# ScalarE warm-up activation given its own destination tile in the AdaLN/FFN kernel's startup

A Trainium2 kernel in raw Bass, reviewed for correctness before it was run.

## The reference

~~~python
import numpy as np
import jax
import jax.numpy as jnp
def _softmax(x, axis=-1):
    return jax.nn.softmax(x, axis=axis)
def _gelu(x):
    return jax.nn.gelu(x, approximate=True)
def _silu(x):
    return jax.nn.silu(x)
def _sigmoid(x):
    return jax.nn.sigmoid(x)
def _layernorm(x, axis=-1, eps=1e-05):
    m = jnp.mean(x, axis=axis, keepdims=True)
    v = jnp.var(x, axis=axis, keepdims=True)
    return (x - m) / jnp.sqrt(v + eps)
def _scatter_add(tgt, idx, src, axis=0):
    return tgt.at[idx].add(src)
def _segment_sum(src, seg, n):
    return jax.ops.segment_sum(src, seg, n)
kernel_name = 'mk_adaln_ffn_d1_seqx_r8_feb0cd'
def setup_inputs(seed: int=0):
    np.random.seed(seed)
    _w = jnp.asarray
    def _rec_inputs():
        import jax
        import jax.numpy as jnp
        _rk = jax.random.key(seed)
        x = -0.0003929 + 0.9999 * jax.random.normal(jax.random.fold_in(_rk, 1), (64, 32, 512), jnp.float32)
        _lenS = 32 - jax.random.randint(jax.random.fold_in(_rk, 7), (64,), 0, max(1, 32 // 4) + 1, jnp.int32)
        _lenS2 = 32 - jax.random.randint(jax.random.fold_in(_rk, 8), (64,), 0, max(1, 32 // 4) + 1, jnp.int32)
        itok_B_8_3872 = jax.random.randint(jax.random.fold_in(_rk, 11), (64,), 8, 3873, jnp.int32)
        return (x, itok_B_8_3872)
    x, itok_B_8_3872 = _rec_inputs()
    def _L0_cond_setup():
        import math
        import jax, jax.numpy as jnp
        import numpy as np
        H, N, B, L = (32, 64, 16, 512)
        DT_MIN, DT_MAX = (0.001, 0.1)
        def _get_kernel(log_dt, C, log_A_real, A_imag, length):
            Cc = C[..., 0] + 1j * C[..., 1]
            dt = jnp.exp(log_dt)
            A = -jnp.exp(log_A_real) + 1j * A_imag
            dtA = A * dt[:, None]
            P = dtA[:, :, None] * jnp.arange(length, dtype=jnp.float32)
            Cs = Cc * (jnp.exp(dtA) - 1.0) / A
            K = 2.0 * jnp.einsum('hn,hnl->hl', Cs, jnp.exp(P)).real
            return K
        key = jax.random.key(seed)
        ks = jax.random.split(key, 6)
        u = jax.random.normal(ks[0], (B, H, L), dtype=jnp.float32)
        length = jax.random.randint(ks[1], (B,), 0, L)
        log_dt = jax.random.uniform(ks[2], (H,), dtype=jnp.float32) * (math.log(DT_MAX) - math.log(DT_MIN)) + math.log(DT_MIN)
        C = jax.random.normal(ks[3], (H, N, 2), dtype=jnp.float32)
        log_A_real = jnp.log(0.5 * jnp.ones((H, N), dtype=jnp.float32))
        A_imag = math.pi * jnp.broadcast_to(jnp.arange(N, dtype=jnp.float32), (H, N))
        D = jax.random.normal(ks[4], (H,), dtype=jnp.float32)
        return {'u': u, 'length': length, 'log_dt': log_dt, 'C': C, 'log_A_real': log_A_real, 'A_imag': A_imag, 'D': D}
    _L0_cond_all = _L0_cond_setup()
    _L0_cond_in = {k: v for k, v in _L0_cond_all.items() if k in ('log_dt', 'C', 'log_A_real', 'A_imag', 'D')}
    del _L0_cond_all
    def _L0_ffn_setup():
        import jax, jax.numpy as jnp
        import numpy as np
        import math
        SQRT7 = math.sqrt(7.0)
        EPS = 1e-05
        def int4_quant(x):
            beta = jnp.mean(jnp.abs(x), axis=-1, keepdims=True)
            x_q = jnp.clip(jnp.round(x * SQRT7 / (beta + EPS)), -8, 7)
            return x_q * (beta * SQRT7) / SQRT7
        def int8_quant(x):
            gamma = jnp.max(jnp.abs(x), axis=-1, keepdims=True)
            x_q = jnp.clip(jnp.round(x * 127.0 / (gamma + EPS)), -128, 127)
            return x_q * gamma / 127.0
        def bitlinear(x, w, scale):
            w_mean = jnp.mean(jnp.abs(w))
            w_q = jnp.clip(jnp.round(w / (w_mean + EPS)), -1.0, 1.0)
            w_eff = w_q * w_mean * scale
            return jnp.einsum('...i,oi->...o', x, w_eff)
        key = jax.random.key(seed)
        ks = jax.random.split(key, 4)
        H, I = (512, 1376)
        B, S = (2, 256)
        x = jax.random.normal(ks[0], (B, S, H), dtype=jnp.float32)
        w_gate = jax.random.uniform(ks[1], (I, H), jnp.float32, -1.0, 1.0) / np.sqrt(H)
        w_up = jax.random.uniform(ks[2], (I, H), jnp.float32, -1.0, 1.0) / np.sqrt(H)
        w_down = jax.random.uniform(ks[3], (H, I), jnp.float32, -1.0, 1.0) / np.sqrt(I)
        ones = jnp.ones((1,), jnp.float32)
        return {'x': x, 'w_gate': w_gate, 'w_up': w_up, 'w_down': w_down, 's_gate': ones, 's_up': ones, 's_down': ones}
    _L0_ffn_all = _L0_ffn_setup()
    _L0_ffn_in = {k: v for k, v in _L0_ffn_all.items() if k in ('w_gate', 'w_up', 'w_down', 's_gate', 's_up', 's_down')}
    del _L0_ffn_all
    return {'x': x, 'itok_B_8_3872': itok_B_8_3872, 'L0_cond_log_dt': _L0_cond_in['log_dt'], 'L0_cond_C': _L0_cond_in['C'], 'L0_cond_log_A_real': _L0_cond_in['log_A_real'], 'L0_cond_A_imag': _L0_cond_in['A_imag'], 'L0_cond_D': _L0_cond_in['D'], 'L0_ffn_w_gate': _L0_ffn_in['w_gate'], 'L0_ffn_w_up': _L0_ffn_in['w_up'], 'L0_ffn_w_down': _L0_ffn_in['w_down'], 'L0_ffn_s_gate': _L0_ffn_in['s_gate'], 'L0_ffn_s_up': _L0_ffn_in['s_up'], 'L0_ffn_s_down': _L0_ffn_in['s_down']}
def reference(x, itok_B_8_3872, L0_cond_log_dt, L0_cond_C, L0_cond_log_A_real, L0_cond_A_imag, L0_cond_D, L0_ffn_w_gate, L0_ffn_w_up, L0_ffn_w_down, L0_ffn_s_gate, L0_ffn_s_up, L0_ffn_s_down):
    import jax
    import jax.numpy as jnp
    def _L0_cond_ref(u, length, log_dt, C, log_A_real, A_imag, D):
        import math
        import jax, jax.numpy as jnp
        import numpy as np
        H, N, B, L = (32, 64, 16, 512)
        DT_MIN, DT_MAX = (0.001, 0.1)
        def _get_kernel(log_dt, C, log_A_real, A_imag, length):
            Cc = C[..., 0] + 1j * C[..., 1]
            dt = jnp.exp(log_dt)
            A = -jnp.exp(log_A_real) + 1j * A_imag
            dtA = A * dt[:, None]
            P = dtA[:, :, None] * jnp.arange(length, dtype=jnp.float32)
            Cs = Cc * (jnp.exp(dtA) - 1.0) / A
            K = 2.0 * jnp.einsum('hn,hnl->hl', Cs, jnp.exp(P)).real
            return K
        Bq, Hq, Lq = u.shape
        mask = (jnp.arange(Lq) < length[:, None]).astype(u.dtype)
        u_m = u * mask[:, None, :]
        kernel = _get_kernel(log_dt, C, log_A_real, A_imag, Lq)
        n = 2 * Lq
        k_f = jnp.fft.rfft(kernel, n=n)
        u_f = jnp.fft.rfft(u_m, n=n)
        y = jnp.fft.irfft(u_f * k_f, n=n)[..., :Lq]
        y = y + u_m * D[:, None]
        return y * mask[:, None, :]
    def _L0_ffn_ref(x, w_gate, w_up, w_down, s_gate, s_up, s_down):
        import jax, jax.numpy as jnp
        import numpy as np
        import math
        SQRT7 = math.sqrt(7.0)
        EPS = 1e-05
        def int4_quant(x):
            beta = jnp.mean(jnp.abs(x), axis=-1, keepdims=True)
            x_q = jnp.clip(jnp.round(x * SQRT7 / (beta + EPS)), -8, 7)
            return x_q * (beta * SQRT7) / SQRT7
        def int8_quant(x):
            gamma = jnp.max(jnp.abs(x), axis=-1, keepdims=True)
            x_q = jnp.clip(jnp.round(x * 127.0 / (gamma + EPS)), -128, 127)
            return x_q * gamma / 127.0
        def bitlinear(x, w, scale):
            w_mean = jnp.mean(jnp.abs(w))
            w_q = jnp.clip(jnp.round(w / (w_mean + EPS)), -1.0, 1.0)
            w_eff = w_q * w_mean * scale
            return jnp.einsum('...i,oi->...o', x, w_eff)
        xq = int4_quant(x)
        gate = bitlinear(xq, w_gate, s_gate)
        up = bitlinear(xq, w_up, s_up)
        gate = jnp.square(jax.nn.relu(gate))
        inter = int8_quant(up * gate)
        return bitlinear(inter, w_down, s_down)
    x = x + _L0_ffn_ref(_L0_cond_ref(x, itok_B_8_3872, L0_cond_log_dt, L0_cond_C, L0_cond_log_A_real, L0_cond_A_imag, L0_cond_D), L0_ffn_w_gate, L0_ffn_w_up, L0_ffn_w_down, L0_ffn_s_gate, L0_ffn_s_up, L0_ffn_s_down)
    return x
_drawn_inputs = setup_inputs
def setup_inputs(seed=0):
    import zlib
    import numpy as np
    out = dict(_drawn_inputs(seed))
    spreads = {'L0_cond_log_A_real': (-0.6931471824645996, 0.2)}
    factors = {}
    for name, (base, spread) in spreads.items():
        noise = np.random.default_rng([zlib.crc32(name.encode()), seed]).standard_normal(out[name].shape)
        drawn = base * np.exp(spread * noise) if base else spread * noise
        out[name] = jnp.asarray(drawn.astype(out[name].dtype))
    for name, factor in factors.items():
        out[name] = (out[name] * factor).astype(out[name].dtype)
    return out
~~~

## The kernel before

This version failed with a data race:

~~~text
RaceCondition: Single-core race (core 0)
WRITE(wsum) without proper synchronization with prior op WRITE(wsum) which is Activation instruction #6, but this WRITE is only synchronized with Activation instructions through #0.
Prior Instruction I-1063 : ACT Activation wait:S[dve_consts]>=1 out=[dt.float32@wsum_set:[[6, 128], [1, 1]]] in=[dt.float32@round_col_set:[[1, 128], [1, 1]], 0, 1, 0] func=ActivationFunctionType.Abs  update:S[act_warm]++1
Current Instruction I-1065 : ACT Activation wait:S[w_loaded00]>=16 out=[dt.bfloat16@int_gate_set:[[5632, 128], [1, 3072]], dt.float32@wsum_set:[[6, 128], [1, 1]]] in=[dt.float32@raw_gate_set:[[5632, 128], [1, 3072]], 0, 1, 0] func=ActivationFunctionType.Abs  update:S[w_summed]++1
~~~

Parts that the change does not touch are left out, as marked.

~~~python
from contextlib import ExitStack
import concourse.bass as bass
from concourse import mybir
P = 128
ALU = mybir.AluOpType
ACT = mybir.ActivationFunctionType
AX = mybir.AxisListType
BF16 = mybir.dt.bfloat16
F32 = mybir.dt.float32
I32 = mybir.dt.int32
I16 = mybir.dt.int16
ROUND = 1.5 * 2.0 ** 23
EPS = 1e-5
SQRT7 = 7.0 ** 0.5
LOG2E = 1.4426950408889634
LN2_HI, LN2_LO = 0.693145751953125, 1.42860677e-06
TWO_PI = (6.28125, 0.0019352436065673828, 6.3618434e-08)
HALF_PI = 1.5707963267948966
def adaln_ffn(nc, x, length, log_dt, C, log_A_real, A_imag, Dskip,
              w_gate, w_up, w_down, s_gate, s_up, s_down, out):
    B, H, L = x.shape
    N = log_A_real.shape[1]
    I = w_gate.shape[0]
    assert B * 2 == P and L == 4 * P and N * 2 == P and w_gate.shape[1] == L
    T = B * H // P
    KB = L // P
    IB = -(-I // P)
    IR = I - (IB - 1) * P
    HG = H // 2
    JB = 32
    JA = L // JB
    CH = [(0, 416), (416, 512), (928, I - 928)]
    NC = len(CH)
    IG = -(-IB // 2)
    SPLIT = 6
    IT_SPLIT = 6
    k_back = nc.dram_tensor("k_back", [H, L + P], F32, kind="Internal")
    with ExitStack() as ctx:
        def sb(name, shape, dt=F32):
            return ctx.enter_context(nc.sbuf_tensor(name, shape, dt))
        def psum(name):
            return ctx.enter_context(nc.psum_tensor(name, [P, 512], F32))
        def sem(name):
            return ctx.enter_context(nc.semaphore(name))
        gate_ps = [psum("gate_ps0"), psum("gate_ps1")]
        up_ps = [psum("up_ps0"), psum("up_ps1")]
        tr_act_ps = psum("tr_act_ps")
        tr_dve_ps = psum("tr_dve_ps")
        conv_ps = psum("conv_ps")
        down_ps = psum("down_ps")
        wt_ps = [up_ps[0], up_ps[1], gate_ps[0], gate_ps[1]]
        DOWN_ACT, DOWN_DVE = (0, 2, 4), (1, 3, 5)
        COPY_ACT, COPY_DVE = (5, 7, 9, 11), (0, 1, 2, 3, 4, 6, 8, 10)
        def down_bank(g):
            return conv_ps if g in DOWN_DVE else down_ps
        ident = sb("ident", [P, P])
        ident_bf = sb("ident_bf", [P, P], BF16)
        averaging = sb("averaging", [P, P])
        zeros = sb("zeros", [HG, P])
        round_col = sb("round_col", [P, 1])
        steps = sb("steps", [P, L])
        par_in = sb("par_in", [HG, 5, 2, N])
        c_in = sb("c_in", [HG, 2, N, 2])
        ldt_in = sb("ldt_in", [HG, 2])
        par = sb("par", [P, 5, HG])
        ex = sb("ex", [P, 2, HG])
        ek = sb("ek", [P, 2 * HG])
        er = sb("er", [P, 2 * HG])
        eq = sb("eq", [P, 2 * HG])
        ei = sb("ei", [P, 2 * HG], I32)
        es = sb("es", [P, 2 * HG], I32)
        em = sb("em", [P, 2 * HG])
        avec = sb("avec", [P, 2, HG])
        inv_a2 = sb("inv_a2", [P, 3, HG])
        dta = sb("dta", [P, 2, 2, HG])
        tk = sb("tk", [P, 2 * HG])
        tr = sb("tr", [P, 2 * HG])
        trig = sb("trig", [P, 2, 2 * HG])
        tz = sb("tz", [P, 2, 2 * HG])
        tq = sb("tq", [P, 2, 2 * HG])
        tw = sb("tw", [P, 2 * HG])
        cs = sb("cs", [P, 2, HG])
        c1 = sb("c1", [P, 2, HG])
        c2 = sb("c2", [P, 2, HG])
        f = sb("f", [P, 2, 2 * HG, JB + 1])
        ka = [sb(f"ka{g}", [P, HG, JA]) for g in range(2)]
        kb = [sb(f"kb{g}", [P, HG, JB]) for g in range(2)]
        d_tail = sb("d_tail", [3 * 32, HG, JB])
        k_sb = sb("k_sb", [3 * 32, HG, JB])
        raw = [sb("raw_gate", [P, IB, L]), sb("raw_up", [P, IB, L]), sb("raw_down", [P, KB, I])]
        w_int = [sb("int_gate", [P, IB, L], I16), sb("int_up", [P, IB, L], I16),
                 sb("int_down", [P, KB, I], I16)]
        w_bits = [t[:].bitcast(BF16) for t in w_int]
        gate_t = sb("gate_t", [P, KB, I], BF16)
        up_t = sb("up_t", [P, KB, I], BF16)
        down_t = sb("down_t", [P, IB, L], BF16)
        wsum = sb("wsum", [P, 3, 2])
        weps = sb("weps", [P, 3])
        winv = sb("winv", [P, 3])
        scl = sb("scl", [P, 3])
        wscale = sb("wscale", [P, 3])
        wscale_dn = sb("wscale_dn", [P, 1])
        len_i = sb("len_i", [P, 1], I32)
        lens = sb("lens", [P, 1])
        x_in = [sb(f"x_in{p}", [P, L]) for p in range(2)]
        x_res = [sb(f"x_res{p}", [P, L]) for p in range(2)]
        toep = [sb(f"toep{p}", [P, 2, L]) for p in range(2)]
        x_t = sb("x_t", [P, KB, P])
        y = sb("y", [P, L])
        y_r = sb("y_r", [P, L])
        ysum = [sb(f"ysum{p}", [P, 1]) for p in range(2)]
        ybe = sb("ybe", [P, 1])
        yinv = sb("yinv", [P, 1])
        yscale = sb("yscale", [P, 1])
        beta = [sb(f"beta{p}", [P, 1]) for p in range(2)]
        gu_scale = [sb(f"gu_scale{p}", [P, 2]) for p in range(2)]
        q_t = [sb(f"q_t{p}", [P, KB, P], BF16) for p in range(2)]
        g2 = [sb(f"g2_{p}", [P, 512]) for p in range(2)]
        inter = sb("inter", [P, I])
        imax = sb("imax", [P, NC])
        gamma = sb("gamma", [P, 1])
        gam127 = sb("gam127", [P, 1])
        iscale = sb("iscale", [P, 1])
        oscale = [sb(f"oscale{p}", [P, 1]) for p in range(2)]
        inter_q = sb("inter_q", [P, I], I16)
        i_t = sb("i_t", [P, IB, P], BF16)
        o_sb = [sb(f"o_sb{p}", [P, L]) for p in range(2)]
        y_low = y_r[:].bitcast(BF16)[:, ::2]
        pt = [inter[:, i * HG * JB // 2:(i + 1) * HG * JB // 2] for i in range(4)]
        steps_i = o_sb[0][:].bitcast(I32)
        par_loaded = sem("par_loaded")
        d_loaded = sem("d_loaded")
        act_warm = sem("act_warm")
        dve_summed = sem("dve_summed")
        rest_loaded = sem("rest_loaded")
        w_loaded = [[sem(f"w_loaded{m}{i}") for i in range(2)] for m in range(3)]
        x_loaded = [sem(f"x_loaded{p}") for p in range(2)]
        res_loaded = [sem(f"res_loaded{p}") for p in range(2)]
        toep_loaded = [sem(f"toep_loaded{p}") for p in range(2)]
        stored = [sem(f"stored{p}") for p in range(2)]
        k_zeroed = sem("k_zeroed")
        k_stored = [sem(f"k_stored{i}") for i in range(3)]
        pool_step = sem("pool_step")
        cs_inputs = sem("cs_inputs")
        cs_ready = sem("cs_ready")
        pool_consts = sem("pool_consts")
        dve_consts = sem("dve_consts")
        dve_step = sem("dve_step")
        zeros_ready = sem("zeros_ready")
        par_packed = sem("par_packed")
        ident_ready = sem("ident_ready")
        par_turned = sem("par_turned")
        par_copied = sem("par_copied")
        tables_ready = sem("tables_ready")
        k_summed = sem("k_summed")
        k_ready = sem("k_ready")
        w_summed = sem("w_summed")
        w_mean_ps = sem("w_mean_ps")
        winv_ready = sem("winv_ready")
        w_rounded = [[sem(f"w_rounded{m}{i}") for i in range(2)] for m in range(3)]
        w_turned = sem("w_turned")
        w_dve_copied = sem("w_dve_copied")
        w_act_copied = sem("w_act_copied")
        down_turned = sem("down_turned")
        down_act_copied = sem("down_act_copied")
        down_dve_copied = sem("down_dve_copied")
        xt_turned = sem("xt_turned")
        xt_copied = sem("xt_copied")
        conv_done = sem("conv_done")
        y_masked = sem("y_masked")
        y_summed = sem("y_summed")
        yscale_ready = sem("yscale_ready")
        y_rounded = sem("y_rounded")
        q_turned = sem("q_turned")
        q_copied = sem("q_copied")
        gu_done = sem("gu_done")
        relu_done = sem("relu_done")
        g2_ready = sem("g2_ready")
        inter_ready = sem("inter_ready")
        inter_quant = sem("inter_quant")
        last_quant = sem("last_quant")
        it_turned = sem("it_turned")
        it_act_copied = sem("it_act_copied")
        it_dve_copied = sem("it_dve_copied")
        down_done = sem("down_done")
        out_ready = sem("out_ready")
        def wait(eng, s, v):
            if not isinstance(v, int) or v > 0:
                eng.wait_ge(s, v)
        def weight_part(m, i):
            first, n = (SPLIT * P, I) if m == 2 else (SPLIT, IB)
            cut = slice(0, first) if i == 0 else slice(first, n)
            return (slice(None), slice(None), cut) if m == 2 else (slice(None), cut, slice(None))
        def in_dram(t, tile, half):
            return t[:, bass.ds(2 * tile + half, 1), :].rearrange("b h s -> b (h s)")
        def half_rows(half):
            return slice(half * B, (half + 1) * B)
        LOOP0, LOOP1 = 2, T - 2
        def iterations(eng, body, last=T):
            for m in range(LOOP0):
                body(m, m // 2, m % 2, m)
            with eng.Fori(LOOP0 // 2, LOOP1 // 2) as i:
                for p in range(2):
                    body(2 * i + p, i, p, None)
            for m in range(LOOP1, last + 1):
                body(m, m // 2, m % 2, m)
        def inner_blocks(k):
            m, g = k // IG, k % IG
            c0, c1 = 2 * g * P, min((2 * g + 2) * P, I)
            bank = wt_ps[k % 4][:].bitcast(I16).rearrange("p (k c) -> p k c", k=KB)
            return (gate_t, up_t)[m][:, :, c0:c1], bank[:, :, 0:c1 - c0]
        def down_blocks(g):
            c, bank = 2 * g, down_bank(g)[:].bitcast(I16)
            if c < IB - 1:
                return down_t[:, c:c + 2, :], bank.rearrange("p (c o) -> p c o", c=2)
            return down_t[0:IR, c, :], bank[0:IR, 0:L]
        PAR_LOADS, REST_LOADS = 5, 5
        K_EARLY = 4
        K_PARTS = [(0, 0, K_EARLY), (0, K_EARLY, HG), (1, 0, HG)]
        block = ctx.enter_context(nc.Block())
        @block.sync
        def _(sp):
            for dst, src in (
                (par_in[:, 0], log_A_real.rearrange("(g h) n -> h g n", g=2)),
                (par_in[:, 1], A_imag.rearrange("(g h) n -> h g n", g=2)),
                (c_in[:].rearrange("h g n c -> h g (n c)"), C.rearrange("(g h) n c -> h g (n c)", g=2)),
            ):
                sp.dma_start(dst, src).then_inc(par_loaded, 16)
            def load_x(tile, p):
                for half in range(2):
                    sp.dma_start(x_in[p][half_rows(half), :], in_dram(x, tile, half)).then_inc(x_loaded[p], 16)
            def load_inner(m, w):
                full = w[0:(IB - 1) * P, :].rearrange("(c p) k -> p c k", p=P)
                sp.dma_start(raw[m][:, 0:SPLIT, :], full[:, 0:SPLIT, :]).then_inc(w_loaded[m][0], 16)
                sp.dma_start(raw[m][:, SPLIT:IB - 1, :], full[:, SPLIT:, :]).then_inc(w_loaded[m][1], 16)
                sp.dma_start(raw[m][0:IR, IB - 1, :], w[(IB - 1) * P:I, :]).then_inc(w_loaded[m][1], 16)
            load_inner(0, w_gate)
            load_x(0, 0)
            load_inner(1, w_up)
            load_x(1, 1)
            down_rows = w_down.rearrange("(c p) i -> p c i", p=P)
            for i in range(2):
                s = weight_part(2, i)
                sp.dma_start(raw[2][s], down_rows[s]).then_inc(w_loaded[2][i], 16)
            sp.wait_ge(zeros_ready, 1)
            for g in range(2):
                heads = k_back.ap()[g * HG:(g + 1) * HG]
                sp.dma_start(heads[:, L:L + P], zeros[:]).then_inc(k_zeroed, 16)
            def load_toep(tile, p):
                src = bass.AP(k_back, (2 * tile) * (L + P), [[1, P], [L + P, 2], [1, L]])
                sp.dma_start(toep[p][:], src).then_inc(toep_loaded[p], 16)
            def store_k(i):
                g, h0, h1 = K_PARTS[i]
                sp.wait_ge(k_ready, i + 1)
                dst = k_back.ap()[g * HG + h0:g * HG + h1, 0:L].rearrange("h (a b) -> a h b", b=JB)
                sp.dma_start(dst, k_sb[32 * i:32 * i + JA, h0:h1, :]).then_inc(k_stored[i], 16)
            store_k(0)
            sp.wait_ge(k_zeroed, 32)
            sp.wait_ge(k_stored[0], 16)
            load_toep(0, 0)
            load_toep(1, 1)
            store_k(1)
            store_k(2)
            sp.wait_ge(k_stored[1], 16)
            sp.wait_ge(k_stored[2], 16)
            def body(m, j, p, k):
                n = m + 2
                if k is None or k < T - 2:
                    sp.wait_ge(xt_turned, n - 1)
                    load_x(n, p)
                    sp.wait_ge(conv_done, n - 1)
                    load_toep(n, p)
                if k is None or k >= 2:
                    sp.wait_ge(out_ready, m - 1)
                    for half in range(2):
                        sp.dma_start(in_dram(out, m - 2, half), o_sb[p][half_rows(half), :]).then_inc(stored[p], 16)
                if k is None or k < T:
                    for half in range(2):
                        sp.dma_start(x_res[p][half_rows(half), :], in_dram(x, m, half)).then_inc(res_loaded[p], 16)
            iterations(sp, body, T + 1)
            for p in range(2):
                sp.wait_ge(stored[p], 32 * (T // 2))
        @block.gpsimd
        def _(pool):
            nc.gpsimd.memset(ident[:], 0.0).then_inc(pool_consts, 1)
            nc.gpsimd.iota(steps_i, pattern=[[1, L]], base=0, channel_multiplier=0).then_inc(pool_consts, 1)
            pool.wait_ge(pool_consts, 1)
            nc.gpsimd.affine_select(out=ident[:], in_=ident[:], compare_op=ALU.not_equal, fill=1.0, base=0,
# ... lines 289 to 321 left out
        def _(pe):
# ... lines 323 to 328 left out
            def mean(m):
# ... lines 330 to 335 left out
                for i in range(2):
                    mm = pe.matmul(down_ps[:, m:m + 1], averaging[:], wsum[:, m, i:i + 1],
                                   start=(i == 0), stop=(i == 1))
                mm.then_inc(w_mean_ps, 1)
# ... lines 340 to 397 left out
            def keep_clock(n):
                for _ in range(n):
                    pe.matmul(conv_ps[:], ident_bf[:], steps[:, 0:L // 2].bitcast(BF16), start=True, stop=True)
            mean(0)
            pe.wait_ge(ident_ready, 1)
            pe.wait_ge(par_copied, 1)
            turn_inner(0, 0, range(3))
            xt(0, 0, 0)
            keep_clock(4)
            pe.wait_ge(tables_ready, 1)
            def k_head(i, h):
                g = K_PARTS[i][0]
                dst = tr_dve_ps[32 * i:32 * i + JA, h * JB:(h + 1) * JB]
                return pe.matmul(dst, ka[g][:, h], kb[g][:, h], start=True, stop=True)
            for h in range(K_EARLY):
                mm = k_head(0, h)
            mm.then_inc(k_summed, 1)
            mean(1)
            pe.wait_ge(tables_ready, 2)
            for h in range(HG):
                k_head(2, h)
                if h >= K_EARLY:
                    mm = k_head(1, h)
            mm.then_inc(k_summed, 1)
            keep_clock(4)
            turn_inner(0, 0, range(3, IG))
            turn_inner(1, IG, range(0, 3))
            keep_clock(3)
            conv(0, 0, 0)
            xt(1, 0, 1)
            turn_inner(1, IG, range(3, IG))
            conv(1, 0, 1)
            pe.wait_ge(k_ready, 3)
            qt(0)
            def products(m, p, c, k):
                c0, cn = CH[c]
                bank = (NC * p + c) % 2
                pe.wait_ge(q_copied, m + 1)
                if k == 0:
                    g_last = (c0 + cn - 1) // (2 * P)
                    for done, own in ((w_act_copied, COPY_ACT), (w_dve_copied, COPY_DVE)):
                        pe.wait_ge(done, sum(1 for b in own if b <= IG + g_last))
                wait(pe, relu_done, NC * m + c - 1)
                wait(pe, inter_ready, NC * m + c - 1)
                for i in range(KB):
                    pe.matmul(gate_ps[bank][:, 0:cn], q_t[p][:, i, :], gate_t[:, i, c0:c0 + cn],
                              start=(i == 0), stop=(i == KB - 1))
                    mm = pe.matmul(up_ps[bank][:, 0:cn], q_t[p][:, i, :], up_t[:, i, c0:c0 + cn],
                                   start=(i == 0), stop=(i == KB - 1))
                mm.then_inc(gu_done, 1)
            def turn_inter(m, k):
                if k == T:
                    pe.wait_ge(y_masked, T)
                    keep_clock(8)
                    pe.wait_ge(last_quant, 1)
                else:
                    pe.wait_ge(inter_quant, m)
                pe.wait_ge(xt_copied, m + 2 if k is None else min(k + 2, T))
                for c in range(IT_SPLIT):
                    mm = pe.transpose(tr_act_ps[:, c * P // 2:(c + 1) * P // 2].bitcast(BF16),
                                      inter_q[:, c * P:(c + 1) * P].bitcast(BF16), ident_bf[:])
                mm.then_inc(it_turned, 1)
                if k == T:
                    pe.wait_ge(inter_quant, m)
                pe.wait_ge(q_copied, m + 1 if k is None else min(k + 1, T))
                for c in range(IT_SPLIT, IB):
                    r = P if c < IB - 1 else IR
                    o = (c - IT_SPLIT) * P // 2
                    mm = pe.transpose(tr_dve_ps[0:r, o:o + P // 2].bitcast(BF16),
                                      inter_q[:, c * P:c * P + r].bitcast(BF16), ident_bf[:])
                mm.then_inc(it_turned, 1)
            def down(m, k):
                pe.wait_ge(it_act_copied, m)
                if k == 1:
                    pe.wait_ge(down_act_copied, len(DOWN_ACT))
                    pe.wait_ge(down_dve_copied, len(DOWN_DVE))
                wait(pe, out_ready, m - 1)
                for c in range(IB):
                    if c == IT_SPLIT:
                        pe.wait_ge(it_dve_copied, m)
                    r = P if c < IB - 1 else IR
                    mm = pe.matmul(down_ps[:], i_t[0:r, c, :], down_t[0:r, c, :],
                                   start=(c == 0), stop=(c == IB - 1))
                mm.then_inc(down_done, 1)
            def body(m, j, p, k):
                if k is None or k < T:
                    products(m, p, 0, k)
                if k is None or k >= 1:
                    turn_inter(m, k)
                if k == 1:
                    turn_down(0)
                if k is None or k < T:
                    products(m, p, 1, k)
                    if k == 0:
                        mean(2)
                    if k == 1:
                        turn_down(1)
                    products(m, p, 2, k)
                    if k == 1:
                        turn_down(2)
                if k is None or k < T - 2:
                    xt(m + 2, j + 1, p)
                if k == 1:
                    turn_down(3)
                    qt(m + 1)
                    turn_down(4)
                    turn_down(5)
                if k is None or k >= 1:
                    down(m, k)
                if k is None or (k < T - 1 and k != 1):
                    qt(m + 1)
                if k is None or k < T - 2:
                    conv(m + 2, j + 1, p)
            iterations(pe, body)
        @block.scalar
        def _(act):
            def weight_sum(m, i):
                act.wait_ge(w_loaded[m][i], 16 if m == 2 or i == 0 else 32)
                nc.scalar.activation(w_bits[m][weight_part(m, i)], raw[m][weight_part(m, i)], ACT.Abs,
                                     accum_out=wsum[:, m, i:i + 1]).then_inc(w_summed, 1)
            def weight_round(m, i):
                act.wait_ge(winv_ready, m + 1)
                cut = weight_part(m, i)
                nc.scalar.activation(w_int[m][cut], raw[m][cut], ACT.Copy,
                                     scale=winv[:, m:m + 1]).then_inc(w_rounded[m][i], 1)
            def weight_copy(k):
                act.wait_ge(w_turned, k + 1)
                dst, src = inner_blocks(k)
                nc.scalar.activation(dst, src, ACT.Sign).then_inc(w_act_copied, 1)
            def down_copy(g):
                act.wait_ge(down_turned, g + 1)
                dst, src = down_blocks(g)
                nc.scalar.activation(dst, src, ACT.Sign).then_inc(down_act_copied, 1)
            def xt_copy(n):
                act.wait_ge(xt_turned, n + 1)
                nc.scalar.copy(x_t[:].rearrange("p k t -> p (k t)"), tr_act_ps[:]).then_inc(xt_copied, 1)
            def y_sum(n, p):
                act.wait_ge(y_masked, n + 1)
                wait(act, q_turned, n)
                nc.scalar.activation(y_r[:], y[:], ACT.Abs, accum_out=ysum[p][:]).then_inc(y_summed, 1)
            def y_round(n):
                act.wait_ge(yscale_ready, n + 1)
                nc.scalar.activation(y_r[:], y[:], ACT.Identity, bias=round_col[:],
                                     scale=yscale[:]).then_inc(y_rounded, 1)
            for g in range(2):
                act.dma_start(ldt_in[:, g:g + 1],
                              log_dt[g * HG:(g + 1) * HG].rearrange("(h a) -> h a", a=1)).then_inc(par_loaded, 16)
            act.wait_ge(zeros_ready, 2)
            for i in range(3):
                g, h0, h1 = K_PARTS[i]
                last = 32 * i + JA - 1
                act.dma_start(d_tail[last:last + 1, h0:h1, JB - 1],
                              Dskip[g * HG + h0:g * HG + h1].rearrange("(a h) -> a h", a=1),
                              allow_slow_non_contiguous=True).then_inc(d_loaded, 16)
            act.wait_ge(dve_consts, 1)
            nc.scalar.activation(wsum[:, 0, 0:1], round_col[:], ACT.Abs).then_inc(act_warm, 1)
            weight_sum(0, 0)
            weight_sum(0, 1)
            weight_round(0, 0)
            weight_sum(1, 0)
            weight_sum(1, 1)
            xt_copy(0)
            weight_round(1, 1)
            weight_copy(5)
            weight_copy(7)
            xt_copy(1)
            y_sum(0, 0)
            weight_copy(9)
            y_round(0)
            weight_copy(11)
            weight_sum(2, 0)
            def body(m, j, p, k):
                def relu_square(c):
                    cn = CH[c][1]
                    bank = (NC * p + c) % 2
                    act.wait_ge(gu_done, NC * m + c + 1)
                    wait(act, inter_ready, NC * m + c - 1)
                    nc.scalar.activation(g2[bank][:, 0:cn], gate_ps[bank][:, 0:cn], ACT.Relu,
                                         scale=gu_scale[p][:, 0:1]).then_inc(relu_done, 1)
                    act.wait_ge(relu_done, NC * m + c + 1)
                    nc.scalar.activation(g2[bank][:, 0:cn], g2[bank][:, 0:cn],
                                         ACT.Square).then_inc(g2_ready, 1)
                if k is None or k < T:
                    act.wait_ge(yscale_ready, m + 1)
                    relu_square(0)
                if k is None or k < T - 1:
                    y_sum(m + 1, 1 - p)
                if k == 1:
                    down_copy(0)
                if k is None or k >= 1:
                    act.wait_ge(it_turned, 2 * m - 1)
                    nc.scalar.copy(i_t[:, 0:IT_SPLIT, :].rearrange("p c t -> p (c t)"),
                                   tr_act_ps[:, 0:IT_SPLIT * P // 2].bitcast(I16)).then_inc(it_act_copied, 1)
                if k is None or k < T:
                    relu_square(1)
                if k is None or k < T - 1:
                    y_round(m + 1)
                if k is None or k < T:
                    relu_square(2)
                if k == 1:
                    down_copy(2)
                if k is None or k < T - 2:
                    xt_copy(m + 2)
                if k == 0:
                    weight_round(2, 0)
                if k == 1:
                    down_copy(4)
            iterations(act, body)
        @block.vector
        def _(dve):
            v = nc.vector
            count = [0]
            def mark(ins):
                ins.then_inc(dve_step, 1)
                count[0] += 1
                return count[0]
            def after(n):
                dve.wait_ge(dve_step, n)
            def step(ins):
                after(mark(ins))
            v.memset(f[:, :, :, 0], 0.0)
            v.memset(round_col[:], ROUND)
            for m in range(2):
                v.memset(raw[m][IR:P, IB - 1, :], 0.0)
            v.memset(averaging[:], 1.0 / (I * L)).then_inc(dve_consts, 1)
            v.memset(zeros[:], 0.0).then_inc(zeros_ready, 1)
            v.memset(d_tail[:], 0.0).then_inc(zeros_ready, 1)
            dve.wait_ge(pool_consts, 3)
            v.tensor_copy(steps[:], steps_i)
            v.tensor_copy(ident_bf[:], ident[:]).then_inc(ident_ready, 1)
            dve.wait_ge(par_loaded, 16 * PAR_LOADS)
            v.tensor_copy(par_in[:, 2], c_in[:, :, :, 0])
            v.tensor_copy(par_in[:, 3], c_in[:, :, :, 1])
            v.tensor_copy(par_in[:, 4], ldt_in[:].rearrange("h (g a) -> h g a", a=1).broadcast_to([HG, 2, N])
                          ).then_inc(par_packed, 1)
            dve.wait_ge(par_turned, 1)
            v.tensor_copy(par[:].rearrange("p i h -> p (i h)"), tr_act_ps[:, 0:5 * HG]).then_inc(par_copied, 1)
            dve.wait_ge(par_copied, 1)
            FACT = [1.0]
            for d in range(1, 8):
                FACT.append(FACT[-1] * d)
            arg = par[:, 0:5:4]
            two = [t[:].rearrange("p (i h) -> p i h", i=2) for t in (ek, er, eq, ei, es)]
            k, r, q, i, s = two
            step(v.tensor_scalar(k, arg, LOG2E, ROUND, ALU.mult, ALU.add))
            step(v.tensor_scalar(k, k, ROUND, -127.0, ALU.subtract, ALU.max))
            step(v.scalar_tensor_tensor(out=r, in0=k, scalar=-LN2_HI, in1=arg, op0=ALU.mult, op1=ALU.add))
            n = mark(v.scalar_tensor_tensor(out=r, in0=k, scalar=-LN2_LO, in1=r, op0=ALU.mult, op1=ALU.add))
            ni = mark(v.tensor_scalar(i, k, 128.0, 127.0, ALU.min, ALU.add))
            after(n)
            n = mark(v.tensor_scalar(q, r, 1.0 / FACT[7], None, ALU.mult))
            after(ni)
            v.tensor_scalar(s, i, 23, None, ALU.logical_shift_left)
            for d in range(6, 0, -1):
                after(n)
                n = mark(v.scalar_tensor_tensor(out=q, in0=q, scalar=1.0 / FACT[d], in1=r,
                                                op0=ALU.add, op1=ALU.mult))
            after(n)
            step(v.scalar_tensor_tensor(out=ex[:], in0=q, scalar=1.0, in1=s.bitcast(F32),
                                        op0=ALU.add, op1=ALU.mult))
            v.tensor_scalar(avec[:, 0], ex[:, 0], -1.0, None, ALU.mult)
            v.tensor_copy(avec[:, 1], par[:, 1])
            v.scalar_tensor_tensor(out=dta[:, 0, 0], in0=ex[:, 0], scalar=-1.0, in1=ex[:, 1],
                                   op0=ALU.mult, op1=ALU.mult)
            v.tensor_tensor(dta[:, 1, 0], par[:, 1], ex[:, 1], ALU.mult)
            v.scalar_tensor_tensor(out=dta[:, 0, 1], in0=ex[:, 0], scalar=-float(JB), in1=ex[:, 1],
                                   op0=ALU.mult, op1=ALU.mult)
            step(v.scalar_tensor_tensor(out=dta[:, 1, 1], in0=par[:, 1], scalar=float(JB), in1=ex[:, 1],
                                        op0=ALU.mult, op1=ALU.mult))
            re, im = (dta[:, i].rearrange("p t h -> p (t h)") for i in range(2))
            half, rest = trig[:, 0], trig[:, 1]
            e = mark(v.tensor_scalar(ek[:], re, LOG2E, ROUND, ALU.mult, ALU.add))
            t = mark(v.tensor_scalar(tk[:], im, 0.15915494309189535, ROUND, ALU.mult, ALU.add))
            after(e)
            e = mark(v.tensor_scalar(ek[:], ek[:], ROUND, -127.0, ALU.subtract, ALU.max))
            after(t)
            t = mark(v.tensor_scalar(tk[:], tk[:], ROUND, None, ALU.subtract))
            after(e)
            e = mark(v.scalar_tensor_tensor(out=er[:], in0=ek[:], scalar=-LN2_HI, in1=re, op0=ALU.mult, op1=ALU.add))
            after(t)
            t = mark(v.scalar_tensor_tensor(out=tr[:], in0=tk[:], scalar=-TWO_PI[0], in1=im,
                                            op0=ALU.mult, op1=ALU.add))
            after(e)
            e = mark(v.scalar_tensor_tensor(out=er[:], in0=ek[:], scalar=-LN2_LO, in1=er[:],
                                            op0=ALU.mult, op1=ALU.add))
            after(t)
            t = mark(v.scalar_tensor_tensor(out=tr[:], in0=tk[:], scalar=-TWO_PI[1], in1=tr[:],
                                            op0=ALU.mult, op1=ALU.add))
            ni = mark(v.tensor_scalar(ei[:], ek[:], 128.0, 127.0, ALU.min, ALU.add))
            after(t)
            t = mark(v.scalar_tensor_tensor(out=tr[:], in0=tk[:], scalar=-TWO_PI[2], in1=tr[:],
                                            op0=ALU.mult, op1=ALU.add))
            e = mark(v.tensor_scalar(eq[:], er[:], 1.0 / FACT[7], None, ALU.mult))
            after(t)
            t = mark(v.tensor_scalar(half, tr[:], 0.5, None, ALU.mult))
            v.tensor_scalar(es[:], ei[:], 23, None, ALU.logical_shift_left)
            after(t)
            t = mark(v.scalar_tensor_tensor(out=rest, in0=half, scalar=-1.0, in1=half, op0=ALU.mult, op1=ALU.min))
            e = mark(v.scalar_tensor_tensor(out=eq[:], in0=eq[:], scalar=1.0 / FACT[6], in1=er[:],
                                            op0=ALU.add, op1=ALU.mult))
            after(t)
            t = mark(v.tensor_scalar(rest, rest, HALF_PI, None, ALU.add))
            after(e)
            e = mark(v.scalar_tensor_tensor(out=eq[:], in0=eq[:], scalar=1.0 / FACT[5], in1=er[:],
                                            op0=ALU.add, op1=ALU.mult))
            after(t)
            t = mark(v.tensor_tensor(tz[:], trig[:], trig[:], ALU.mult))
            coef = [1.0]
            for d in range(1, 8):
                coef.append(-coef[-1] / ((2 * d) * (2 * d + 1)))
            after(e)
# ... lines 709 to 842 left out
            dve.wait_ge(w_loaded[2][1], 16)
            v.tensor_reduce(wsum[:, 2, 1:2], raw[2][weight_part(2, 1)], AX.XY, ALU.add,
                            apply_absolute_value=True).then_inc(dve_summed, 1)
            STEPS = 6
            BEFORE = [count[0]]
# ... lines 848 to 924 left out
_INS = ['x', 'itok_B_8_3872', 'L0_cond_log_dt', 'L0_cond_C', 'L0_cond_log_A_real', 'L0_cond_A_imag', 'L0_cond_D',
        'L0_ffn_w_gate', 'L0_ffn_w_up', 'L0_ffn_w_down', 'L0_ffn_s_gate', 'L0_ffn_s_up', 'L0_ffn_s_down']
_OUTS = [((64, 32, 512), 'float32')]
def kernel(**inputs):
# ... lines 929 to 934 left out
    for name in _INS:
        a = _np.ascontiguousarray(inputs[name])
        arrays[f"in_{name}_dram"] = a
        args.append(nc.dram_tensor(f"in_{name}_dram", a.shape, _mybir.dt.from_np(a.dtype), kind="ExternalInput").ap())
    for i, (shape, dtype) in enumerate(_OUTS):
        dt = _mybir.dt.from_np(_np.dtype(dtype))
        args.append(nc.dram_tensor(f"out_{i}_dram", shape, dt, kind="ExternalOutput").ap())
# ... lines 942 to 945 left out
~~~

## The change

The startup runs one small `ACT.Abs` activation on ScalarE before any weight has arrived, so that the activation table is in place when the first weight sum begins. The warm-up result now goes to a private `[P, 1]` tile, `warm`, instead of a column of `wsum`, so the accumulator outputs of `weight_sum` are the only ScalarE writers of `wsum`. The `act_warm` semaphore, on which nothing waited, is removed.

~~~diff
--- before.py
+++ after.py
@@ -58,8 +58,9 @@
         averaging = sb("averaging", [P, P])
         zeros = sb("zeros", [HG, P])
         round_col = sb("round_col", [P, 1])
         steps = sb("steps", [P, L])
+        warm = sb("warm", [P, 1])
         par_in = sb("par_in", [HG, 5, 2, N])
         c_in = sb("c_in", [HG, 2, N, 2])
         ldt_in = sb("ldt_in", [HG, 2])
         par = sb("par", [P, 5, HG])
@@ -129,9 +130,8 @@
         pt = [inter[:, i * HG * JB // 2:(i + 1) * HG * JB // 2] for i in range(4)]
         steps_i = o_sb[0][:].bitcast(I32)
         par_loaded = sem("par_loaded")
         d_loaded = sem("d_loaded")
-        act_warm = sem("act_warm")
         dve_summed = sem("dve_summed")
         rest_loaded = sem("rest_loaded")
         w_loaded = [[sem(f"w_loaded{m}{i}") for i in range(2)] for m in range(3)]
         x_loaded = [sem(f"x_loaded{p}") for p in range(2)]
@@ -549,9 +549,9 @@
                 act.dma_start(d_tail[last:last + 1, h0:h1, JB - 1],
                               Dskip[g * HG + h0:g * HG + h1].rearrange("(a h) -> a h", a=1),
                               allow_slow_non_contiguous=True).then_inc(d_loaded, 16)
             act.wait_ge(dve_consts, 1)
-            nc.scalar.activation(wsum[:, 0, 0:1], round_col[:], ACT.Abs).then_inc(act_warm, 1)
+            nc.scalar.activation(warm[:], round_col[:], ACT.Abs)
             weight_sum(0, 0)
             weight_sum(0, 1)
             weight_round(0, 0)
             weight_sum(1, 0)
~~~

## The check

The check is the build for the chip, then a run in the instruction-level simulator with its race detector on. The run must end, and the outputs must be finite and agree with the reference within bounds. The ways it can end:

A. it passes
B. a data race: two accesses to the same memory (SBUF, PSUM or DRAM) that nothing orders, a PSUM bank conflict among them
C. a semaphore race: a wait that different increments can meet, or an increment or clear that is not ordered with a wait and can change what the wait sees
D. deadlock or hang: instructions wait on each other for ever, whether the build finds the cycle, the simulator stops, or the run times out
E. NaN or inf turns up in an output or on the way
F. wrong values: finite, but they differ from the reference by more than the check allows
G. a read of memory that was never written or still holds another tile's data, or an access out of bounds
H. the build refuses the kernel: no space, an operand or instruction that the hardware rules do not allow, or a check of the builder such as low-precision accumulation
I. the chip stops the program with an error

## The review, before the run

**The reported race.** The old warm-up and `weight_sum(0, 0)` both wrote `wsum[:, 0, 0:1]` on ScalarE with no wait between them. The warm-up is now `nc.scalar.activation(warm[:], round_col[:], ACT.Abs)`. No shown line reads `warm` or writes it again, so this pair is gone.

`round_col` is memset on DVE before the `averaging` memset that carries `dve_consts`, and ScalarE waits `dve_consts >= 1`. The old warm-up made the same read and was not reported.

**Removed semaphore.** The diff drops the declaration and the only shown increment of `act_warm`. No shown line waits on it.

**Space.** The tiles come to about 203 KiB per partition against roughly 208 KiB usable. One 4-byte column, even padded, fits.

**Other `wsum` writers.** ScalarE writes (0,0), (0,1), (1,0), (1,1) and (2,0), all different columns. DVE writes (2,1) and raises `dve_summed`. That makes five `w_summed` increments plus one `dve_summed`. The waits in `mean` are not shown and must match: a wait for six would hang.

**`w_int` written twice.** `weight_sum` puts its discarded output in `w_bits`, and `weight_round` rewrites the same bytes. The chain `w_summed`, `mean`, `w_mean_ps`, `winv_ready` orders them.

**Weight loads.** Part 1 of gate and up gets two DMAs and is awaited at 32. The down parts get one each, awaited at 16. Rows 96..127 of the last block are memset before `dve_consts`.

**Steady loop, closed by lines:**
- `g2`: `relu_done` sits between Relu and Square, and `inter_ready >= 3m+c-1` frees the bank used two products earlier.
- `y_r`: `y_sum` waits `q_turned`, and `y_round` waits `yscale_ready`.
- `i_t`: ScalarE waits `it_turned >= 2m-1`, which PE raises after the previous `down`.
- `tr_act_ps` and `tr_dve_ps`: `turn_inter` waits `xt_copied` and `q_copied`, capped at T.
- `down_ps`: `down` waits `out_ready >= m-1`, and at k=1 all six down copies.
- `x_in` and `toep`: reloads wait `xt_turned` and `conv_done >= n-1`.
- `stored`: 8 tiles × 2 DMAs × 16 = 256 = `32 * (T // 2)`.

**Early Toeplitz loads.** Tiles 0 and 1 need heads 0..3, which is `K_EARLY = 4`, behind `k_stored[0]` and `k_zeroed >= 32`. The overlapping read ends at element L+P-2 of the head, inside the row.

**Least trusted place.** The first trip's `products` takes over the banks of the weight transposes. `wt_ps[k % 4]` puts block 11 in `gate_ps[1]`, and ScalarE reads it in `weight_copy(11)`, after `y_round(0)`.

Product c=1 writes `gate_ps[1][:, 0:512]`. Its `g_last` is 927 // 256 = 3, so it waits for blocks up to 9. That is `w_act_copied >= 3`, while block 11 is the fourth ScalarE copy. Its `relu_done` and `inter_ready` waits are for 0 and are skipped.

`q_copied >= 1` should only follow from `y_round(0)`, which precedes `weight_copy(11)`. By shown lines, nothing orders this write after that read. In time the copy should finish well before, since `qt(0)`, the q copy and product 0 lie between.

Whether it is reported depends on hidden waits in `qt` and `conv`, and on whether a wait for 3 also credits a fourth increment that has already arrived. The old run stopped at `weight_sum(0, 0)`, right after the warm-up, so that run says nothing about this point.

Product c=0 has a milder form. Blocks 8 and 10 in `up_ps[0]` and `gate_ps[0]` are DVE copies. They are covered by `q_copied` only if DVE makes them before the q copy, in lines not shown.

**Numerics.** The change affects no value that reaches the output. The weight sums get the same inputs, and the accumulator result no longer shares its column with the warm-up.

The repair is local and complete for the reported pair. The bank handover looks like standing startup code rather than part of this repair, so a pass is more likely, with a second race the main alternative.

A 0.57, B 0.28, C 0.02, D 0.04, E 0.01, F 0.04, G 0.02, H 0.01, I 0.01

Forecast: A

## The result

The version failed with a data race.

~~~text
PsumBankConflict: PSUM bank conflict (core 0): PE WRITE(gate_ps1) and the earlier Activation READ(gate_ps1) both use PSUM bank 1, partitions 0-31, and nothing orders them: the earlier instruction is Activation instruction #20 and engine PE is only synchronized with Activation instructions through #19. Two engines may not access one 2048-byte PSUM bank within the same 32-partition quadrant at the same time, reads included and whether or not their bytes overlap (here partitions 0-127 on Activation and 0-127 on PE): the bank is one single-ported RAM per partition and the hardware does not arbitrate. On trn2 the NEFF runs to completion and NRT reports TRAINIUM_NC_ERROR_TYPE_PSUM_COLLISION (NRT_EXEC_COMPLETED_WITH_ERR, code 1004), a colliding read can return corrupted data and a colliding Activation or DVE write is mostly dropped; measured for every pairing of a PE write, an Activation read or write and a DVE read or write in one block, clean across quadrants and across banks. Order the two with a semaphore wait, or put them on different banks. (neuron-cc's scheduler fences such pairs, in a pass concourse does not run; Tile serializes the accesses to each PSUM bank.)
Prior Instruction I-1091 : ACT Activation wait:S[w_turned]>=12 out=[dt.bfloat16@up_t_set+1280:[[5504, 128], [1376, 4], [1, 96]]] in=[dt.int16@gate_ps1_set:[[1024, 128], [256, 4], [1, 96]], 0, 1, 0] func=ActivationFunctionType.Sign  update:S[w_act_copied]++1
Current Instruction I-485 :  PE Matmult wait:S[w_dve_copied]>=7 out=[dt.float32@gate_ps1_set:[[512, 128], [1, 512]]] in=[dt.bfloat16@gate_t_set+416:[[5504, 128], [1, 512]], dt.bfloat16@q_t0_set:[[512, 128], [1, 128]]] start_tensor_calc=True stop_tensor_calc=False tile_size=(128, 128) tile_position=(0, 0) 
~~~

## The repair

A later version passed the same check. Against the failing version:

~~~diff
--- before.py
+++ after.py
@@ -428,21 +428,20 @@
             turn_inner(1, IG, range(3, IG))
             conv(1, 0, 1)
             pe.wait_ge(k_ready, 3)
             qt(0)
             def products(m, p, c, k):
                 c0, cn = CH[c]
                 bank = (NC * p + c) % 2
                 pe.wait_ge(q_copied, m + 1)
                 if k == 0:
-                    g_last = (c0 + cn - 1) // (2 * P)
-                    for done, own in ((w_act_copied, COPY_ACT), (w_dve_copied, COPY_DVE)):
-                        pe.wait_ge(done, sum(1 for b in own if b <= IG + g_last))
+                    pe.wait_ge(w_dve_copied, len(COPY_DVE))
+                    pe.wait_ge(w_act_copied, len(COPY_ACT) if c else COPY_ACT.index(IG + 1) + 1)
                 wait(pe, relu_done, NC * m + c - 1)
                 wait(pe, inter_ready, NC * m + c - 1)
                 for i in range(KB):
                     pe.matmul(gate_ps[bank][:, 0:cn], q_t[p][:, i, :], gate_t[:, i, c0:c0 + cn],
                               start=(i == 0), stop=(i == KB - 1))
                     mm = pe.matmul(up_ps[bank][:, 0:cn], q_t[p][:, i, :], up_t[:, i, c0:c0 + cn],
                                    start=(i == 0), stop=(i == KB - 1))
                 mm.then_inc(gu_done, 1)
             def turn_inter(m, k):
~~~

## Why

The fault lies in the first trip of `products`, which takes over the PSUM banks that the weight transposes used. It is not in the warm-up change. The handover lines were already in the kernel before the change, and the earlier run stopped sooner, at the `wsum` pair.

**Who holds the bank.** With I = 1376, IB is 11 and IG is 6. Weight block 11 is the last block of the up weights, columns 1280 to 1375. By `bank = wt_ps[k % 4]` it sits in `wt_ps[3]`, which is `gate_ps[1]`. `COPY_ACT` is `(5, 7, 9, 11)`, so ScalarE reads that bank in `weight_copy(11)`. The message confirms this. The prior instruction waits `S[w_turned]>=12`, applies Sign, reads `gate_ps1_set` and writes 96 columns from `up_t_set+1280`.

**Who overwrites it.** In `products(0, 0, 1, 0)`, `bank = (NC * p + c) % 2` is 1, so the first matmul writes `gate_ps[1][:, 0:512]`. The message shows this too: `gate_t_set+416` is the start of chunk 1.

**What the waits cover.** The k == 0 waits are sized by the weight columns the chunk reads, not by the bank it writes. For c = 1, `g_last` is 927 // 256 = 3, so only blocks up to 9 count.
- DVE blocks 0, 1, 2, 3, 4, 6 and 8 give 7. This is the `S[w_dve_copied]>=7` in the message.
- ScalarE blocks 5, 7 and 9 give 3. Block 11 would be the fourth increment.
- `relu_done` and `inter_ready` would be waited at 0, and `wait` skips a value of 0.

Counting ScalarE's listed operations from the warm-up, which the earlier message calls #6, puts `weight_copy(9)` at #18, `y_round(0)` at #19 and `weight_copy(11)` at #20. A wait for 3 on `w_act_copied` reaches #18. The path from `y_round(0)` to `q_copied` would explain #19, though part of it is in lines left out. The message says PE is synchronised through #19 and the read is #20, so the gap is exactly one instruction. Chunk 2 does wait for all four ScalarE copies, but PE issues it after chunk 1.

**The repair.** The line that removes the conflict is `pe.wait_ge(w_act_copied, len(COPY_ACT) if c else COPY_ACT.index(IG + 1) + 1)`. For c = 1 it waits for 4. ScalarE reaches 4 only when `weight_copy(11)` has completed, so PE's write comes after that read. This is real ordering, not a silenced check. For c = 0 the value is 2 and for c = 2 it is 4, both as before.

The other line, `pe.wait_ge(w_dve_copied, len(COPY_DVE))`, raises the DVE wait from 6 to 8 for c = 0 and from 7 to 8 for c = 1. It has no part in the reported pair. It makes explicit that DVE has left blocks 8 and 10, in `up_ps[0]` and `gate_ps[0]`, before chunk 0 writes those banks.

**Not settled.** PE reached chunk 1 with no report on chunk 0, so its DVE reads were probably ordered through lines left out. Whether the old DVE counts alone would pass beside the new ScalarE wait is not run. The warm-up change did its own job: this run got past the `wsum` pair.

## On a chip

It can do harm: the Trainium skill's PSUM page says that a TensorE write and a ScalarE read of one bank and quadrant at the same time raise `PSUM_COLLISION`, end with status 1004 and can give the reader wrong data, here in `up_t` columns 1280 to 1375. The code does not exclude the overlap, but chunk 0's matmuls stand between `y_round(0)` and the write, so ScalarE would have to be late; no chip run or timing is shown.

## The review in hindsight

The review found the fault exactly: block 11 in `gate_ps[1]`, `g_last` 3, a wait for three copies when the fourth is needed, and `q_copied` reaching only as far as `y_round(0)`. It still chose A.

Two steps moved it. One was "In time the copy should finish well before". That is an argument from timing, and the check asks for order. The other was "The bank handover looks like standing startup code rather than part of this repair, so a pass is more likely". Yet the review itself had noted that the earlier run "says nothing about this point", so the age of the lines was no evidence.

It also left open "whether a wait for 3 also credits a fourth increment that has already arrived". A wait for 3 is satisfied without the fourth increment, so it proves nothing about it.

The doubt about `qt` and `conv` was fair, since their bodies are left out. The shown ScalarE order narrows it: after `weight_copy(11)` come its own increment, then `weight_sum(2, 0)`, then the first loop body. The shown PE uses of those signals before chunk 1 are the waits for 2 and 3 on `w_act_copied` and skipped waits, and `mean(2)` comes after chunk 1.

## What to carry to other kernels

When a PSUM bank passes from one job to another, check the waits against each other engine's last access to that bank as well as against the data the new job needs; here the two counts differed by one copy. A wait for n orders nothing against increment n+1, however long ago that increment probably arrived. After a repair of a race that stopped the run early, treat all later code as unchecked, even code the repair does not touch.
